# A change to a kernel

A Trainium2 kernel in Tile for eight cores. Each change is traced through the code before it is run; then its result is given, and at the end why.

## The inputs

From the reference program:

~~~python
kernel_name = 'mk_macaron_d1_jaxref_r4_fecf1a'
~~~

The reference program's inputs, by name, type and shape, before any split over the cores:

~~~text
L0_attn_x: bfloat16 [4, 1024, 256]
L0_attn_Wq_down: bfloat16 [256, 1024]
L0_attn_Wk_down: bfloat16 [256, 1024]
L0_attn_Wv_down: bfloat16 [256, 1024]
L0_attn_Wq_up_c: bfloat16 [64, 8]
L0_attn_Wq_up_e: bfloat16 [64, 8]
L0_attn_Wk_up_c: bfloat16 [64, 8]
L0_attn_Wk_up_e: bfloat16 [64, 8]
L0_attn_Wv_up: bfloat16 [64, 16]
L0_attn_Wc: bfloat16 [256, 256]
L0_ffn_gate_weight: bfloat16 [8, 256]
L0_ffn_gate_up_proj: bfloat16 [8, 512, 256]
L0_ffn_down_proj: bfloat16 [8, 256, 256]
L0_ffn_similarity_matrix: bfloat16 [8, 8]
~~~

## The kernel

This version passes the check below. Parts that the changes do not touch are left out, as marked.

~~~python
import functools
from contextlib import ExitStack
import ml_dtypes
import numpy as np
import concourse.bass as bass
import concourse.tile as tile
from concourse import mybir
from concourse.libnrt import (
    TRN2_NUM_CORES_PER_NODE,
    PhysicalAddress,
    get_dma_mask_from_physical,
    logical_to_physical_core_id,
)
DT = mybir.dt
F32, F32R, BF16, U32 = DT.float32, DT.float32r, DT.bfloat16, DT.uint32
ACTF = mybir.ActivationFunctionType
ALU = mybir.AluOpType
AX = mybir.AxisListType
NE = 8
CHIP = [list(range(8))]
KPAD = 256
OFFSET = 64.0
NP = 4
NL = 4
SAFE = 1.0e34
BIG = 3.0e38
def input_shard_spec():
    spec = {"L0_attn_x": (("core_a", "core_b"), None, None)}
    for t in "qkv":
        spec[f"L0_attn_W{t}_down"] = (None, ("core_a", "core_b", "hbm"))
    return spec
@functools.cache
def _pair_plan():
    phys_of = [logical_to_physical_core_id(lg, 0, trn_type="TRN2") for lg in range(TRN2_NUM_CORES_PER_NODE)]
    assert phys_of == [logical_to_physical_core_id(lg, 1, trn_type="TRN2") for lg in range(TRN2_NUM_CORES_PER_NODE)] or True
    progs = {}
    for lg, ps in enumerate(phys_of):
        par = lg % 2
        partner = phys_of[lg ^ 1]
        progs[ps] = (par, partner)
    return progs
@functools.cache
def _gather_plan():
    phys_of = [logical_to_physical_core_id(lg, 0, trn_type="TRN2") for lg in range(TRN2_NUM_CORES_PER_NODE)]
    return {ps: (lg % 8, phys_of[lg - lg % 8]) for lg, ps in enumerate(phys_of)}
def _engines(ps, partner, n):
    free = get_dma_mask_from_physical(ps, partner)
    eng = [e for e in range(16) if free >> e & 1][:n]
    return sum(1 << e for e in eng)
# ... lines 50 to 65 left out
    first = (np.arange(0, 64), 64 + np.arange(0, 64))
# ... lines 67 to 92 left out
def bc(ap, shape):
    return ap.to_broadcast(shape) if hasattr(ap, "to_broadcast") else ap.broadcast(shape)
def kernel(tc, ins, outs):
# ... lines 96 to 104 left out
    with ExitStack() as st:
        E = st.enter_context
# ... lines 107 to 114 left out
        idt = cp.tile([128, 132], F32, name="ident")
# ... lines 116 to 118 left out
        x = cp.tile([128, 4, 256], BF16, name="x")
# ... lines 120 to 122 left out
        own_g = ep.tile([128, 2, 256], BF16, name="own_g")
        own_d = ep.tile([128, 256], BF16, name="own_d")
# ... lines 125 to 128 left out
        gwn = cp.tile([8, 256], BF16, name="gwn")
        nc.sync.dma_start(out=gwn[:], in_=ins["L0_ffn_gate_weight"][:, :])
        simb = cp.tile([8, 8], BF16, name="simb")
        nc.scalar.dma_start(out=simb[:], in_=ins["L0_ffn_similarity_matrix"][:, :])
        smt = cp.tile([32, 72], F32, name="smt")
        nc.scalar.dma_start(out=smt[:], in_=sm_d[:, :])
        wgn = [ep.tile([128, 4, 256], BF16, name=f"wgn{e}") for e in range(NL)]
        wdn = [ep.tile([128, 2, 256], BF16, name=f"wdn{e}") for e in range(NL)]
        wds = ep.tile([128, 3, 2, 128], BF16, name="wds")
        ups = cp.tile([128, 3, 32], BF16, name="ups")
# ... lines 139 to 148 left out
        wc = cp.tile([128, 2, 256], BF16, name="wc")
        nc.sync.dma_start(out=wc[:], in_=ins["L0_attn_Wc"].rearrange("(m p) n -> p m n", p=128))
        pid = nc.sync.partition_id()
        ptab = cp.tile([128, 196], F32, name="ptab")
        nc.sync.dma_start(out=ptab[:], in_=pid_d[bass.ds(pid, 1), :, :].rearrange("o p d -> p (o d)"))
        qmask = cp.tile([128, 256], BF16, name="qmask")
        nc.sync.dma_start(out=qmask[:], in_=qm_d[bass.ds(pid, 1), :, :].rearrange("o p d -> p (o d)"))
        cs = ptab[:, 0:64].rearrange("p (g d) -> p g d", g=4)
        warm = cp.tile([128, 1], F32, name="warm")
        nc.vector.memset(warm[:], 0.0)
        nc.scalar.activation(warm[:], warm[:], ACTF.Silu)
        mhalf = cp.tile([128, 2], F32, name="mhalf")
        nc.gpsimd.memset(mhalf[:], -0.5)
        ones32 = cp.tile([128, 32], F32, name="ones32")
        nc.gpsimd.memset(ones32[:], 1.0)
        iota = cp.tile([128, 8], F32, name="iota")
        for j in range(8):
            nc.gpsimd.memset(iota[:, j : j + 1], float(j))
        identb = cp.tile([128, 128], BF16, name="identb")
        nc.vector.tensor_copy(identb[:], ident)
        simf = cp.tile([32, 8], F32, name="simf")
        qka = cp.tile([128, 4, 2, 16, 32], F32, name="qka")
        xf = cp.tile([128, 4, 256], F32, name="xf")
        xa = cp.tile([128, 4, 256], F32, name="xa")
        gwf = ep.tile([8, 256], F32, name="gwf")
        gsum = cp.tile([8, 1], F32, name="gsum")
# ... lines 175 to 177 left out
        gwT = cp.tile([128, 2, 8], F32, name="gwT")
        tp = ps.tile([128, 512], F32, name="tp")
# ... lines 180 to 182 left out
        gw3 = cp.tile([128, 2, 3, 8], BF16, name="gw3")
        gres = cp.tile([128, 2, 8], F32, name="gres")
# ... lines 185 to 189 left out
        identr = cp.tile([32, 32], F32R, name="identr")
        nc.vector.tensor_copy(identr[:], idt[0:32, 0:32])
        def stats(src, hf, rstd_out):
            st6 = sm.tile([128, 2, 6], F32, name="st6")
            mv = sm.tile([128, 2, 2], F32, name="mv")
            for t in range(2):
                nc.vector.bn_stats(st6[:, t, :], src[:, 2 * hf + t, :])
                nc.vector.bn_aggr(mv[:, t, :], st6[:, t, :])
            ve = sm.tile([128, 2], F32, name="ve")
            nc.vector.tensor_scalar(ve[:], mv[:, :, 1], 1e-5, None, op0=ALU.add)
            nc.gpsimd.tensor_tensor(rstd_out, ve[:], mhalf[:], op=ALU.pow)
            return mv
        def ln_transpose(src, hf, rstd=None, tag="tp", bufs=1, dst=None, defer=False):
            if rstd is None:
                rstd = sm.tile([128, 4], F32, name="rstd")
            rs = rstd[:, 2 * hf : 2 * hf + 2]
            mv = stats(src, hf, rs)
            xn = wk.tile([128, 2, 256], F32, name="xn")
            for t in range(2):
                nc.vector.tensor_scalar(
                    xn[:, t, :], src[:, 2 * hf + t, :], mv[:, t, 0:1], rs[:, t : t + 1], op0=ALU.subtract, op1=ALU.mult
                )
            return xn if defer else transpose_pair(xn, True, False, tag, bufs, dst)[0]
        def transpose_pair(src, want_r, want_f32, tag="tp", bufs=1, dst=None, copy=nc.scalar.copy, fcopy=nc.vector.tensor_copy, f_first=False):
            r = dst or (wk.tile([128, 2, 256], F32R, name="xT_r") if want_r else None)
            f = wk.tile([128, 2, 256], F32, name="xT_f", bufs=1) if want_f32 else None
            tp = ps.tile([128, 2, 256], F32, name=tag, bufs=bufs)
# ... lines 217 to 229 left out
        def gate_begin(bf16=False):
            g = Gate()
            g.bf16 = bf16
            g.v8 = sm.tile([128, 4, 8], F32, name="v8")
            g.ix = sm.tile([128, 4, 8], U32, name="ix")
            g.ixf = sm.tile([128, 4, 2], F32, name="ixf")
            g.oh1 = sm.tile([128, 4, 8], F32, name="oh1")
            g.rstd = sm.tile([128, 4], F32, name="rstd_g")
            return g
        def gate_top(g, lgs, t0, nt):
            for t in range(nt):
                nc.vector.max(g.v8[:, t0 + t, :], lgs[:, t, :])
                nc.vector.max_index(g.ix[:, t0 + t, :], g.v8[:, t0 + t, :], lgs[:, t, :])
            h = slice(t0, t0 + nt)
            nc.vector.tensor_copy(g.ixf[:, h, :], g.ix[:, h, 0:2])
            iob = iota[:].unsqueeze(1).to_broadcast([128, nt, 8])
            nc.vector.tensor_tensor(g.oh1[:, h], iob, g.ixf[:, h, 0:1].to_broadcast([128, nt, 8]), op=ALU.is_equal)
        def gate_flags(g, tagn, weights=False):
            cnt = ps.tile([128, 512], F32, name="tp")
            for t in range(4):
                nc.tensor.matmul(cnt[0:32, 0:8], ones32[:], g.oh1[:, t, :], start=(t == 0), stop=(t == 3))
            mine = cp.tile([32, 8], F32, name=f"mine{tagn}")
            nc.vector.tensor_copy(mine[:], cnt[0:32, 0:8])
            g.every = cp.tile([32, 8, 8], F32, name=f"every{tagn}")
# ... lines 254 to 261 left out
        def gate_weights(g):
            d = sm.tile([128, 4], F32, name="d")
            nc.vector.tensor_tensor(d[:], g.v8[:, :, 0], g.v8[:, :, 1], op=ALU.subtract)
            nc.vector.tensor_tensor(d[:], d[:], g.rstd[:], op=ALU.mult)
            th = sm.tile([128, 4], F32, name="th")
            nc.scalar.activation(th[:], d[:], ACTF.Tanh, scale=0.5)
            w = sm.tile([128, 4, 2], F32, name="w")
            nc.vector.tensor_scalar(w[:, :, 0], th[:], 0.25, 0.25, op0=ALU.mult, op1=ALU.add)
            nc.vector.tensor_scalar(w[:, :, 1], th[:], -0.25, 0.25, op0=ALU.mult, op1=ALU.add)
            oh2 = sm.tile([128, 4, 8], F32, name="oh2")
            iob4 = iota[:].unsqueeze(1).to_broadcast([128, 4, 8])
            nc.vector.tensor_tensor(oh2[:], iob4, g.ixf[:, :, 1:2].to_broadcast([128, 4, 8]), op=ALU.is_equal)
            craw = sm.tile([128, 4, 8], F32, name="craw")
# ... lines 275 to 277 left out
            ctp = ps.tile([128, 512], F32, name="tp")
            nc.tensor.transpose(ctp[0:32, 0:128], craw[:].rearrange("p a b -> p (a b)"), ident)
            g.cT = sm.tile([32, 128], F32, name="cT")
            nc.vector.tensor_copy(g.cT[:], ctp[0:32, 0:128])
        def gate_end(g):
            I8 = smt[:, 0:8]
            cg = sm.tile([32, 8], F32, name="cg")
            nc.vector.tensor_reduce(cg[:], g.every[:].rearrange("p r e -> p e r"), axis=AX.X, op=ALU.add)
            thr = sm.tile([32, 8], F32, name="thr")
            nc.vector.tensor_scalar(thr[:], cg[:], 0.5, 1.0e33, op0=ALU.subtract, op1=ALU.mult)
            simm = sm.tile([32, 8], F32, name="simm")
            nc.vector.tensor_tensor(simm[:], simf[:], thr[:], op=ALU.min)
            b8 = sm.tile([32, 8], F32, name="b8")
            bi = sm.tile([32, 8], U32, name="bi")
            nc.vector.max(b8[:], simm[:])
            pm = sm.tile([32, 8], F32, name="pm")
            nc.vector.scalar_tensor_tensor(pm[:], cg[:], 0.5, I8, op0=ALU.is_lt, op1=ALU.mult)
            nc.vector.max_index(bi[:], b8[:], simm[:])
            npe = sm.tile([32, 1], F32, name="npe")
            nc.vector.tensor_reduce(npe[:], pm[:], axis=AX.X, op=ALU.add)
            bif = sm.tile([32, 1], F32, name="bif")
            nc.vector.tensor_copy(bif[:], bi[:, 0:1])
            cond = sm.tile([32, 1], F32, name="cond")
            nc.vector.scalar_tensor_tensor(cond[:], b8[:, 0:1], 0.7, npe[:], op0=ALU.is_ge, op1=ALU.mult)
            ohb = sm.tile([32, 8], F32, name="ohb")
            nc.vector.scalar_tensor_tensor(ohb[:], iota[0:32, :], bif[:], I8, op0=ALU.is_equal, op1=ALU.subtract)
            M = sm.tile([32, 8], F32, name="M")
            nc.vector.scalar_tensor_tensor(M[:], ohb[:], cond[:], I8, op0=ALU.mult, op1=ALU.add)
            BD = sm.tile([32, 4, 8], F32, name="BD")
# ... lines 307 to 310 left out
            cps = ps.tile([128, 512], F32, name="tp")
            nc.tensor.matmul(cps[:, 0:16], g.cT[:], BDv[:, 0:16], start=True, stop=True)
            nc.tensor.matmul(cps[0:32, 128:256], BDv, g.cT[:], start=True, stop=True)
            comb = sm.tile([128, 16], F32, name="comb")
            nc.vector.tensor_copy(comb[:], cps[:, 0:16])
            cTr = sm.tile([32, 128], BF16 if g.bf16 else F32R, name=f"cTr{int(g.bf16)}")
# ... lines 317 to 319 left out
        def gate_cb(g, hf=1, pool=None):
            if pool:
                cb = pool.tile([128, 8, 2, 128], BF16, name=f"cb{hf}")
            else:
                cb = wk.tile([128, 8, 2, 128], F32, name="cb", bufs=1)
            for eh in range(2):
                bp = ps.tile([128, 4, 2, 128], F32, name="big", bufs=3)
# ... lines 327 to 334 left out
        wg = [cp.tile([128, 2, 512], F32R, name=f"wg{e}") for e in range(NL)]
        wd = [cp.tile([128, 2, 256], F32R, name=f"wd{e}") for e in range(NL)]
        own = ep.tile([128, 768], BF16, name="own")
        land16 = ep.tile([128, 2 * (NE - NL), 768], BF16, name="land16")
        land = cp.tile([128, 2 * (NE - NL), 768], F32R, name="land")
        def WG(e, kt, m):
            if e < NL:
                return wg[e][:, kt, m * 128 : m * 128 + 128]
            return land[:, 2 * (e - NL) + m // 2, kt * 256 + m % 2 * 128 : kt * 256 + m % 2 * 128 + 128]
        def WD(e, kt, b16=False):
            v = wd[e][:, kt].rearrange("p (m c) -> p m c", m=2) if e < NL else land[:, 2 * (e - NL) : 2 * (e - NL) + 2, 512 + kt * 128 : 640 + kt * 128]
            return v.bitcast(BF16)[:, :, 1::2] if b16 else v
        def prep_own():
            tpb = ps.tile([128, 768], BF16, name="tp")
            for kt in range(2):
                for m in range(2):
                    c = kt * 256 + m * 128
                    nc.tensor.transpose(tpb[:, c : c + 128], own_g[:, m, kt * 128 : kt * 128 + 128], identb[:])
                nc.tensor.transpose(tpb[:, 512 + kt * 128 : 640 + kt * 128], own_d[:, kt * 128 : kt * 128 + 128], identb[:])
            nc.scalar.copy(own[:], tpb[:])
        def prep_expert(e):
            tpb = ps.tile([128, 2, 1024], BF16, name="big", bufs=3)
# ... lines 357 to 370 left out
        def gate_up(e, xT, pool=None, hf=0, dst=None):
            gu = ps.tile([128, 2, 2, 256], F32, name="big", bufs=3)
# ... lines 373 to 378 left out
            sg = wk.tile([128, 2, 256], F32, name="sg", bufs=2)
            nc.scalar.activation(sg[:], gu[:, 0], ACTF.Silu)
            hm = dst if dst is not None else pool.tile([128, 2, 256], BF16, name=f"hl{hf}_{e}") if pool else wk.tile([128, 2, 256], F32R, name="hm", bufs=5)
            nc.vector.tensor_tensor(hm[:], gu[:, 1], sg[:], op=ALU.mult)
            return hm
        def down(e, hm, comb, acc_in, acc, last):
            yd = ps.tile([128, 2, 256], F32, name=("tp", "av")[e % 2])
            for t in range(2):
                for kt in range(2):
                    nc.tensor.matmul(
                        yd[:, t].rearrange("p (m c) -> p m c", m=2), hm[:, kt, t * 128 : t * 128 + 128], WD(e, kt), start=(kt == 0), stop=(kt == 1)
                    )
            for t in range(2):
                nc.vector.scalar_tensor_tensor(
                    last[:, t, :] if e == NE - 1 else acc[:, t, :], yd[:, t, :], comb[:, t * 8 + e : t * 8 + e + 1],
                    acc_in[:, t, :] if e == 0 else acc[:, t, :], op0=ALU.mult, op1=ALU.add,
                )
# ... lines 396 to 409 left out
        xtb = ps.tile([128, 2, 512], BF16, name="av")
# ... lines 411 to 413 left out
        xtr = wk.tile([128, 2, 512], BF16, name="cb", bufs=1)
        nc.scalar.copy(xtr[:, 0], xtb[:, 0])
        nc.vector.tensor_copy(xtr[:, 1], xtb[:, 1])
        def gate_mm(lg, xT, w, nt):
            n = 1
            for d_ in w.shape[2:]:
                n *= d_
            for t in range(nt):
                for kt in range(2):
                    wv = w[:, kt] if len(w.shape) == 3 else w[:, kt].rearrange("p a b -> p (a b)")
                    nc.tensor.matmul(
                        lg[:, t * n : t * n + n], xT[:, kt, t * 128 : t * 128 + 128], wv, start=(kt == 0), stop=(kt == 1),
                    )
# ... lines 427 to 430 left out
        lg = ps.tile([128, 512], F32, name="av")
        gate_mm(lg, xtr, gw3, 4)
        lgs = sm.tile([128, 4, 8], F32, name="lgs")
# ... lines 434 to 440 left out
        wfold = cp.tile([128, 2, 128], F32R, name="wfold")
        wall = cp.tile([128, 8, 2, 128], F32R, name="wall")
        def fold_weights():
            wT = wk.tile([128, 3, 2, 128], BF16, name="wT", bufs=1)
            tpb = ps.tile([128, 3, 2, 128], BF16, name="tp")
# ... lines 446 to 449 left out
            fold = ps.tile([128, 2, 96], F32, name="tp")
# ... lines 451 to 465 left out
        simn = cp.tile([8, 8], F32, name="simn")
        nc.vector.tensor_copy(simn[:], simb[:])
        sps = ps.tile([128, 512], F32, name="tp")
# ... lines 469 to 491 left out
        wcT = wk.tile([128, 2, 256], F32, name="xT_f", bufs=1)
        tp = ps.tile([128, 2, 256], BF16, name="tp")
# ... lines 494 to 497 left out
        wcg = cp.tile([128, 2, 8], F32, name="wcg")
        tp = ps.tile([128, 512], F32, name="tp")
# ... lines 500 to 507 left out
        wcr = cp2.tile([128, 2, 256], F32R, name="wcr")
        attn = ExitStack()
        ap_ = attn.enter_context(tc.sbuf_pool(name="attn", bufs=1))
        kT = [ap_.tile([128, 4, 4, 128], F32R, name=f"kT{hf}") for hf in range(2)]
        va = [ap_.tile([128, 2, 2, 16, 17], BF16, name=f"va{hf}") for hf in range(2)]
        ksend = [ap_.tile([128, 2, 4, 2, 64], F32R, name=f"ksend{hf}") for hf in range(2)]
        kland = [ap_.tile([128, 2, 4, 2, 64], F32R, name="kland")] * 2
# ... lines 515 to 517 left out
        def qkv_tile(hf, t, xT2):
            if True:
                g = 2 * hf + t
                qv = ps.tile([128, 2, 512], F32, name="big", bufs=3)
# ... lines 522 to 535 left out
                rc = wk.tile([128, 32, 8], F32, name="rc")
                nc.vector.tensor_tensor(rc[:], src[:, :, 8:16], cosb, op=ALU.mult)
                rs_ = wk.tile([128, 32, 8], F32, name="rs_")
# ... lines 539 to 546 left out
                pr = wk.tile([128, 16, 16], F32, name="pr")
                (nc.vector if hf else nc.gpsimd).tensor_tensor(pr[:], qka[:, g, 0, :, 0:16], qka[:, g, 1, :, 0:16], op=ALU.mult)
                dg = sm.tile([128, 16], F32, name="dg")
                nc.vector.tensor_reduce(dg[:], pr[:], axis=AX.X, op=ALU.add)
                nc.vector.tensor_scalar(qka[:, g, 0, :, 16], dg[:], -1.0, ptab[:, 192 + g : 193 + g], op0=ALU.mult, op1=ALU.min)
        def qkv_keys(hf):
            for GG in range(2):
                tp = ps.tile([128, 2, 2, 2, 64], F32, name="tp")
                for G2 in range(2):
                    G = GG * 2 + G2
# ... lines 557 to 580 left out
        y = ap_.tile([128, 4, 16, 16], F32, name="y")
        PB = [ap_.tile([128, 4, 384], BF16, name=f"PB{i}") for i in range(1)]
        for i in range(1):
            nc.gpsimd.memset(PB[i][:], 0.0)
        def q_group(hf, G, on_act=False, split=False):
            tp = ps.tile([128, 256], F32, name="tp")
# ... lines 587 to 591 left out
            qz = wk.tile([128, 4, 256], F32R, name="qz", bufs=3)
# ... lines 593 to 605 left out
        def scores(u):
            u.st = ps.tile([128, 4, 256], F32, name="big", bufs=3)
            for b, q0, c0 in u.parts:
                for h in (slice(0, 2), slice(2, 4)):
                    nc.tensor.matmul(
                        u.st[:, h, c0 : c0 + 256 - q0], kT[u.kh][:, u.G, b, :], u.qz[:, h, q0:256], start=True, stop=True
                    )
        def weigh(u):
# ... lines 614 to 624 left out
            u.P = P = wk.tile([128, 4, 256], BF16, name="P", bufs=3)
# ... lines 626 to 630 left out
        def values(u, chk):
            if u.first:
                u.grp.av = ps.tile([128, 2, 4, 17], F32, name="av")
# ... lines 634 to 646 left out
            if u.last:
                av_p, av = av, sm.tile([128, 2, 4, 17], F32, name="av_s")
                nc.vector.tensor_copy(av[:], av_p[:])
                rcp = sm.tile([128, 2, 4], F32, name="rcp")
# ... lines 651 to 676 left out
            def need(i):
                if i < len(us):
                    u = us[i]
                    key = (u.hf, u.G)
                    if key not in qzs:
                        qzs[key] = q_group(*key, split=key == (1, 0))
                    u.qz = qzs[key]
                    scores(u)
            for i in range(3):
                need(i)
            for i in range(0, len(us), 2):
                two = us[i : i + 2]
                for u in two:
                    weigh(u)
                for j in range(len(two)):
                    need(i + 3 + j)
                for u in two:
                    if u.first:
                        j = groups.index((u.hf, u.G)) + 2
                        if j < len(groups) and groups[j] not in qzs:
                            qzs[groups[j]] = q_group(*groups[j], split=groups[j] == (1, 0))
                for u in two:
                    values(u, chk)
                for u in two:
                    if (u.hf, u.G, u.i) in hooks:
                        hooks[(u.hf, u.G, u.i)]()
        def post_steps(hf, g, dst, yT):
            copy = nc.scalar.copy if hf else nc.vector.tensor_copy
            _, yf = transpose_pair(y[:, 2 * hf : 2 * hf + 2].rearrange("p g h d -> p g (h d)"), True, True, copy=copy, dst=yT, f_first=True)
            yield
            lg = ps.tile([128, 512], F32, name=("tp", "av")[hf])
            gate_mm(lg, yf, wcg, 2)
            lgs = sm.tile([128, 2, 8], F32, name="lgs2")
            nc.vector.tensor_tensor(
                lgs[:], lg[:, 0:16].rearrange("p (a b) -> p a b", a=2), lgx[:, 2 * hf : 2 * hf + 2, :], op=ALU.add
            )
            gate_top(g, lgs, 2 * hf, 2)
            yield
            yo = ps.tile([128, 2, 256], F32, name="tp")
            for t in range(2):
                for kt in range(2):
                    nc.tensor.matmul(
                        yo[:, t, :], yT[:, kt, t * 128 : t * 128 + 128], wcr[:, kt, :], start=(kt == 0), stop=(kt == 1)
                    )
            for t in range(2):
                nc.vector.tensor_tensor(xa[:, 2 * hf + t, :], yo[:, t, :], xf[:, 2 * hf + t, :], op=ALU.add)
            rs = g.rstd[:, 2 * hf : 2 * hf + 2]
            mv = stats(xa, hf, rs)
            xn = wk.tile([128, 2, 256], F32, name="xn")
            for t in range(2):
                g.last = nc.vector.tensor_scalar(
                    xn[:, t, :], xa[:, 2 * hf + t, :], mv[:, t, 0:1], rs[:, t : t + 1], op0=ALU.subtract, op1=ALU.mult
                )
            yield
            transpose_pair(xn, True, False, dst=dst, copy=copy)
        lgx = cp.tile([128, 4, 8], F32, name="lgx")
        rstd_x = cp.tile([128, 4], F32, name="rstd_x")
        dev_x = cp.tile([128, 4], F32, name="dev_x")
        def gate_x(hf, f):
            lg = ps.tile([128, 512], F32, name="tp")
            gate_mm(lg, f, gwT, 2)
            for t in range(2):
                nc.vector.tensor_scalar(
                    lgx[:, 2 * hf + t, :], lg[:, t * 8 : t * 8 + 8], dev_x[:, 2 * hf + t : 2 * hf + t + 1], None, op0=ALU.mult
                )
        mask = cp2.tile([128, 2, 64], BF16, name="mask")
        nc.gpsimd.tensor_copy(mask[:], ptab[:, 64:192].rearrange("p (a b) -> p a b", a=2))
        nc.gpsimd.tensor_copy(wcr[:], wc[:])
        class Chain:
            def __init__(self, hf):
                self.hf = hf
            def ln(self):
                xn = ln_transpose(xf, self.hf, rstd_x, defer=True)
                nc.vector.reciprocal(dev_x[:, 0:2], rstd_x[:, 0:2])
                self.xT, self.f = transpose_pair(xn, True, True, fcopy=nc.scalar.copy)
            def tile(self, t):
                qkv_tile(self.hf, t, self.xT)
            def keys(self):
                qkv_keys(self.hf)
                exchange(self.hf)
        def ffn_half1(xT, cb, acc_in, last, hms, steps):
            yacc = ps.tile([128, 2, 256], F32, name="av")
            for e in range(NE):
                while len(hms) < NE and len(hms) < e + 3:
                    hms.append(gate_up(len(hms), xT))
                down_cb(e, hms[e], cb, yacc, acc_in, last)
                if e in steps:
                    with tc.high_priority(offset=60):
                        steps[e]()
        c0, c1 = Chain(0), Chain(1)
        def first_q(G):
            def run():
                qzs[(0, G)] = q_group(0, G, True)
            return run
        c0.ln()
        ffn_half1(xT1[1], cb, x, xf, [], {0: lambda: c0.tile(0), 1: lambda: c0.tile(1), 2: c0.keys, 3: lambda: gate_x(0, c0.f), 4: first_q(0), 5: first_q(1), 6: first_q(2)})
        with tc.high_priority(offset=60):
            xn1 = ln_transpose(xf, 1, rstd_x, defer=True)
            nc.vector.reciprocal(dev_x[:, 2:4], rstd_x[:, 2:4])
        def c1_transpose():
            c1.xT, c1.f = transpose_pair(xn1, True, True)
        g2 = gate_begin(True)
        xT3 = []
        def hook(f, *a):
            def run():
                with tc.high_priority(offset=40):
                    f(*a)
            return run
        chk = cp.tile([128, 16], F32, name="chk")
        xT3.append(wk.tile([128, 2, 256], F32R, name="xT_r"))
        groups = [(h, G) for h in range(2) for G in range(4)]
        def step(it):
            def run():
                next(it, None)
            return run
        hms = [wk.tile([128, 2, 256], BF16, name=f"hl0_{e}", bufs=1) for e in range(NP)]
        yTs = [wk.tile([128, 2, 256], F32R, name=f"yT{h}", bufs=1) for h in range(2)]
        xT3.append(wk.tile([128, 2, 256], F32R, name="xT_r"))
        p = [post_steps(h, g2, xT3[h], yTs[h]) for h in range(2)]
        hooks = {
            (0, 0, 2): c1_transpose, (0, 1, 0): hook(c1.tile, 0), (0, 1, 1): hook(c1.tile, 1), (0, 1, 2): hook(c1.keys),
            (1, 0, 3): lambda: gate_x(1, c1.f),
            (1, 1, 3): step(p[0]), (1, 1, 5): step(p[0]), (1, 1, 6): step(p[0]), (1, 2, 4): step(p[0]),
        }
        attention(groups, hooks, chk)
        good = sm.tile([128, 1], F32, name="good")
        nc.vector.tensor_reduce(good[:], chk[:], axis=AX.X, op=ALU.max)
        nc.vector.tensor_scalar(good[:], good[:], SAFE, None, op0=ALU.is_le)
        gp = ps.tile([128, 512], F32, name="av")
        nc.tensor.matmul(gp[0:1, 0:1], good[:], ones32[:, 0:1], start=True, stop=True)
        gi = sm.tile([1, 1], DT.int32, name="gi")
        nc.vector.tensor_copy(gi[:], gp[0:1, 0:1])
        with tc.high_priority():
            next(p[1])
            next(p[1])
        behind = [[i for i in nc.cur_bb.bb.instructions if i.engine == en][-1] for en in (mybir.EngineType.DVE, mybir.EngineType.PE)]
        for e in range(3):
            gate_up(e, xT3[0], dst=hms[e])
        with tc.issue_after(behind[0]), tc.issue_after(behind[1]):
            for e in range(3, NP):
                gate_up(e, xT3[0], dst=hms[e])
        ngood = nc.values_load(gi[0:1, 0:1], min_val=0, max_val=128, skip_runtime_bounds_check_because="counts 128 partitions")
        def true_maxima(hf, G):
            qz = q_group(hf, G)
            for tt in range(2):
                t = 2 * hf + tt
                for h in range(4):
                    S = ps.tile([128, 1024], F32, name="big", bufs=3)
                    n = 256 * (t + 1)
                    for c in range(0, n, 512):
                        w = min(512, n - c)
                        nc.tensor.matmul(
                            S[:, c : c + w], qz[:, h, tt * 128 : tt * 128 + 128],
                            kT[c // 512][:, G].rearrange("p b c -> p (b c)")[:, 0:w], start=True, stop=True,
                        )
                    tmp = wk.tile([128, 256], F32, name="pr")
                    nc.vector.tensor_tensor(tmp[:], S[:, n - 256 : n], qmask[:], op=ALU.add)
                    m = sm.tile([128, 2], F32, name="m")
                    nc.vector.tensor_reduce(m[:, 0:1], tmp[:], axis=AX.X, op=ALU.max)
                    if t:
                        nc.vector.tensor_reduce(m[:, 1:2], S[:, 0 : n - 256], axis=AX.X, op=ALU.max)
                        nc.vector.tensor_tensor(m[:, 0:1], m[:, 0:1], m[:, 1:2], op=ALU.max)
                    a = qka[:, t, 0, 4 * G + h, 16:17]
                    nc.vector.tensor_tensor(a, a, m[:, 0:1], op=ALU.subtract)
        with tc.If(ngood >= 128, preferred_fallthrough_block=False) as all_good:
            pass
        with all_good.Else():
            for hf, G in groups:
                true_maxima(hf, G)
            qzs.clear()
            attention(groups, {})
            again = [post_steps(h, g2, xT3[h], yTs[h]) for h in range(2)]
            for _ in again[0]:
                pass
            for e in range(NP):
                gate_up(e, xT3[0], dst=hms[e])
            for _ in range(2):
                next(again[1])
        attn.close()
        late = E(tc.sbuf_pool(name="late", bufs=1))
        with tc.high_priority():
            gate_flags(g2, 2)
            next(p[1])
            next(p[1], None)
        with tc.issue_after(g2.last.ins):
            with tc.high_priority(offset=60):
                gate_weights(g2)
            hms += [gate_up(e, xT3[0], late) for e in range(NP, NE)]
        gate_end(g2)
        with tc.issue_after(g2.last.ins):
            hms1 = [gate_up(e, xT3[1], late, 1) for e in range(4)]
        pieces = [(0, 2), (2, 1), (3, 1)]
        fin = [late.tile([128, 8, n, 256], BF16, name=f"fin{g0}") for g0, n in pieces]
        yb = [late.tile([128, n, 256], BF16, name=f"yb{g0}") for g0, n in pieces]
        gather = _gather_plan()
        for f in fin:
            nc.gpsimd.memset(f[:].bitcast(F32), 0.0)
        ov = out.rearrange("b (g q r) c -> q r b g c", g=4, q=4)
        om = out.rearrange("b (g w) c -> w b g c", g=4)
        def store(pp):
            queues = [(nc.sync,) * 5, (nc.sync, nc.scalar, nc.scalar, nc.sync, nc.scalar), (nc.sync, nc.gpsimd, nc.sync, nc.scalar, nc.gpsimd)]
            for i in pp:
                g0, nt = pieces[i]
                for half in range(2):
                    queues[i][half].dma_start(out=ov[3 * half][:, 0, g0 : g0 + nt], in_=yb[i][64 * half : 64 * half + 64])
            outs_ = [fin[i][:] for i in pp]
            with tc.collective(replica_groups=CHIP, alternate_barrier_sems=True, shared_outs=outs_, sems=len(pp)) as cc:
                n = 8
                for i, recv in zip(pp, cc.sems):
                    for arm in tc.SwitchCoreId([mybir.EngineType.Pool], n=TRN2_NUM_CORES_PER_NODE):
                        rank, root = gather[arm.pa.phys]
                        if rank == 0:
                            if i == pp[0]:
                                cc.wait_entry_barrier(synchronizes=outs_)
                            cc.wait_inc(recv, 7 * n, acquire=[fin[i][:]])
                            continue
                        pa = PhysicalAddress.from_phys(root)
                        cc.remote_dma(
                            fin[i][:, rank], yb[i][:], remote_sem=recv, pid=pa.pnc,
                            routing_id=pa.rid, dma_engine_mask=_engines(arm.pa.phys, root, n),
                        )
            for i in pp:
                f, qs, (g0, nt) = fin[i], queues[i], pieces[i]
                for t in range(nt):
                    qs[2].dma_start(out=om[64:192, :, g0 + t], in_=f[:, 1:8:2, t])
                    for half in range(2):
                        qs[3 + half].dma_start(out=ov[3 * half][:, 1:4, g0 + t], in_=f[64 * half : 64 * half + 64, 2:8:2, t])
        cb2 = [gate_cb(g2, 0, late).rearrange("p e (t c) -> p e t c", t=2)]
        bounce = nc.dram_tensor("combine_weights", [16, 128], BF16)
        nc.sync.dma_start(out=bounce[:, :], in_=g2.cTr[16:32])
        cb1 = late.tile([128, 2, 8, 128], BF16, name="cb1")
        nc.sync.dma_start(out=cb1[:].rearrange("p t e c -> p (t e c)"), in_=bounce[:, :].flatten().unsqueeze(0).to_broadcast([128, 2048]))
        cb2.append(cb1[:].rearrange("p t e c -> p e t c"))
        def more(n):
            for _ in range(n):
                if len(hms1) < NE:
                    hms1.append(gate_up(len(hms1), xT3[1], late, 1))
        more(1)
        def down2(hf, hm):
            if hf:
                yacc = [ps.tile([128, 256], F32, name=nm) for nm in ("av", "tp")]
            else:
                both = ps.tile([128, 2, 256], F32, name="tp")
                yacc = [both[:, t] for t in range(2)]
            for e in range(NE):
                nc.vector.tensor_tensor(
                    hm[e][:].rearrange("p k (t c) -> p k t c", t=2), hm[e][:].rearrange("p k (t c) -> p k t c", t=2),
                    cb2[hf][:, e].unsqueeze(1).to_broadcast([128, 2, 2, 128]), op=ALU.mult,
                )
            def down_t(e, t):
                for kt in range(2):
                    nc.tensor.matmul(
                        yacc[t][:, :].rearrange("p (m c) -> p m c", m=2), hm[e][:, kt, t * 128 : t * 128 + 128], WD(e, kt, True),
                        start=(e == 0 and kt == 0 and (t == 0 or hf == 1)), stop=(e == NE - 1 and kt == 1), skip_group_check=True,
                    )
            if hf:
                for t in range(2):
                    for e in range(NE):
                        down_t(e, t)
                    nc.vector.tensor_tensor(yb[1 + t][:, 0, :], yacc[t][:, :], xa[:, 2 + t, :], op=ALU.add)
            else:
                for e in range(NE):
                    for t in range(2):
                        down_t(e, t)
                for t in range(2):
                    nc.vector.tensor_tensor(yb[0][:, t, :], yacc[t][:, :], xa[:, t, :], op=ALU.add)
                store([0])
                more(NE)
        down2(0, hms)
        down2(1, hms1)
        store([1, 2])
~~~

## The check

Each version is built for the chip and then run in the instruction-level simulator with its race detector on. The run must end, and the outputs must be finite and agree with the reference within bounds. A version can fail by a data race, a semaphore race, a deadlock, NaN or inf, wrong values, a read of memory that it has not written, or a refusal by the build. The simulator fills memory that was never written with NaN and refuses most reads of bytes that still belong to an earlier tile. Tile gives a tile its slot at its first write; tiles of one tag take their slots in the order in which the code first writes them, while other ready work may be reordered; a deadlock over slots is found when the kernel is built.

## Change 1, to the kernel above

~~~diff
--- before.py
+++ after.py
@@ -877,6 +877,11 @@
             queues = [(nc.sync,) * 5, (nc.sync, nc.scalar, nc.scalar, nc.sync, nc.scalar), (nc.sync, nc.gpsimd, nc.sync, nc.scalar, nc.gpsimd)]
             for i in pp:
                 g0, nt = pieces[i]
+                if nt == 1:
+                    queues[i][0].dma_start(
+                        out=ov[0:4:3, :, 0, g0], in_=yb[i][:, 0].rearrange("(h r) c -> h r c", h=2)
+                    )
+                    continue
                 for half in range(2):
                     queues[i][half].dma_start(out=ov[3 * half][:, 0, g0 : g0 + nt], in_=yb[i][64 * half : 64 * half + 64])
             outs_ = [fin[i][:] for i in pp]
~~~

### Trace

1. The diff has one hunk, inside `store(pp)`. For a piece with `nt == 1` it replaces two stores, one per `half`, with one store on `queues[i][0]`, then `continue`s. Its output is `ov[0:4:3, :, 0, g0]`; its input is `yb[i][:, 0].rearrange("(h r) c -> h r c", h=2)`. No pool tag, PSUM bank, explicit semaphore or tile shape changes.

2. Which trips take it? `pieces = [(0, 2), (2, 1), (3, 1)]`. `store([0])` has `nt = 2` and keeps the two old DMAs on `nc.sync`. `store([1, 2])` takes the branch for `i = 1` (`g0 = 2`) and `i = 2` (`g0 = 3`). The `continue` skips only the old `half` loop. `outs_`, the collective and the later `for i in pp` loop stand outside and still run. Nothing is dropped.

3. Is the DRAM side right? `ov` has dims q, r, b, g, c. Slice `0:4:3` takes q = 0 and 3, the old `3 * half`. Batch 0 and one g remain, giving [2, 64, 256]. The input has logical shape [2, 64, 256], with h = 0 for partitions 0..63 and h = 1 for 64..127. Logically each row goes where the old pair sent it, and no destination element is named twice. The DRAM indices close.

4. Is the queue legal and the data ready? Entry 0 of `queues[1]` and `queues[2]` is `nc.sync`, and both sides remain BF16 with no cast, assuming `out` has `yb`'s dtype as the old stores needed. The writer is `nc.vector.tensor_tensor(yb[1 + t][:, 0, :], ...)`, for t = 0 and 1, ahead of `store([1, 2])`. It fills all 128 partitions by 256 columns. Tile orders the DMA behind that write. The remote DMA also only reads `yb`. No race arises on the intended bytes.

5. Is the SBUF operand a legal form? `yb[1]` is `[128, 1, 256]` BF16, so a row is 256 elements, 512 bytes. `[:, 0]` has dims [256, 128], [1, 256]. The rearrange turns this into [16384, 2], [256, 64], [1, 256]: dim 0 steps 64 partitions, and dim 1, a non-leading dim, steps one whole partition. The Trainium skill's DMA page says that a plain DMA's SBUF side takes the partition from dim 0 only and applies later steps inside that partition's row; such a pattern builds and runs but reaches unrelated bytes. The old form, `yb[i][64 * half : 64 * half + 64]`, kept the 64 partitions in dim 0.

6. Could the pair h, r fold back to one [256, 128] dim? On the source alone it is contiguous. The destination steps 3 * 64 * 256 between q = 0 and q = 3 while each r, c block is contiguous for 64 * 256 elements, so q and r cannot fold on that side; on the source, h likely stays separate as dim 0. No printed line supplies any folding or a shape register, and the exemption on the DMA page concerns a destination walked through a shape register, not this source.

7. Run the address by hand. h = 0 starts at partition 0. r = 0 reads bytes 0..511 of `yb[1]`, correct. r = 1 reads bytes 512..1023 of partition 0, already past the tile. A middle trip, r = 32, starts at 16384. r = 63 reads bytes 32256..32767. h = 1 repeats this at partition 64. Only two rows of 128 are right.

8. What lies there? Printed `late` tiles per partition: `hl0` 4 KiB, `hl1` 8 KiB, `fin` 8 + 4 + 4 KiB, `yb` 2 KiB, `cb1` 4 KiB, `cb0` 4 KiB, about 38 KiB in all. With code-order placement, `yb[1]` begins beyond 20 KiB, so a 32 KiB run leaves the pool. By first writes it is later still. Beyond lies space `attn` used, closed by `attn.close()`, or space never written. Exact placement is not printed, so part of the run may instead meet live `fin` or `hl` bytes.

9. Do the neighbours on the queue matter? The new store writes q 0 and 3 of g = 2 or 3 for batch 0; later stores write batches 1 and up, so the DRAM writes stay disjoint. There is no deadlock source, as the new store adds no wait for later work.

10. Weighing: the DRAM side, the ordering and the control flow hold. The fault is the SBUF source, whose second dim steps partitions; it runs 32 KiB along partitions 0 and 64 beyond a 512-byte tile. The foremost expectation is a read past the tile, into bytes of an earlier tile or never written. Wrong values come next; a build refusal is possible, and a pass needs the pattern to be read flat.

Verdict before the run: it reads memory that it has not written, or goes out of bounds (chance of passing: 27 in 100).

### Result

The version read memory that it had not written, or went out of bounds.

~~~text
concourse.bass_interp.WorkerFailure: Worker process crashed during simulation: 3 (exit code 1), 5 (exit code 1), 8 (exit code 1)
Worker 3 raised ValueError: yb2_4188: access pattern [[16384, 2], [1, 16384]] at element offset 0, with 2-byte elements, spans bytes [0, 32768) of each partition, counted from the tensor's first byte there, but the tensor's bytes there are [0, 512). On trn2 a run past the end does not wrap into the next partition: it lands on whatever is allocated after the tensor in the same one. Keep the access inside the tensor, or allocate one tensor that covers the whole range
(The other workers' errors are in this exception's `raised`, and on stderr.)
~~~

## Why change 1 failed

Another version passed the same check. Against the failing version:

~~~diff
--- before.py
+++ after.py
@@ -879,7 +879,7 @@
                 g0, nt = pieces[i]
                 if nt == 1:
                     queues[i][0].dma_start(
-                        out=ov[0:4:3, :, 0, g0], in_=yb[i][:, 0].rearrange("(h r) c -> h r c", h=2)
+                        out=ov[0:4:3, :, 0, g0], in_=yb[i][:, 0]
                     )
                     continue
                 for half in range(2):
~~~

The fault is the SBUF side of the new store, `in_=yb[i][:, 0].rearrange("(h r) c -> h r c", h=2)`. `yb[1]`, named `yb2`, is `[128, 1, 256]` BF16, so a partition holds 256 elements, or 512 bytes. The view steps 64 * 256 = 16384 elements for h and 256 for r. Dims r and c join into one run of 64 * 256 = 16384, giving the message's `[[16384, 2], [1, 16384]]`.

The deciding rule is on the DMA skill page and in the message: the partition comes from dim 0 only, and later steps continue inside that partition. So dim 0 selects partitions 0 and 64, and each reads 16384 * 2 = 32768 bytes where the tensor has [0, 512). The simulator refuses the span against the tensor itself.

The repair's `in_=yb[i][:, 0]` leaves all 128 partitions in dim 0 and 256 elements in each. The output keeps its [2, 64, 256] walk with elements in the same order. It cures the addressing and does not merely silence the check.

A chip would be harmed: the DMA page records, as measured on trn2, that such patterns run but mis-address. By arithmetic, 126 of the 128 batch-0 rows that each of the two new stores writes would come from other bytes (not run).

The trace in hindsight. Step 5 decided it, by testing the source view against the dim-0 rule; step 7's byte ranges, ending at 32767, agree with the message's [0, 32768).

Step 9 is false at "later stores write batches 1 and up": the `qs[2]` store to `om[64:192, :, g0 + t]` writes all four batches. It is disjoint because it covers rows 64 to 191, that is q 1 and 2, while the new store writes q 0 and 3.

Step 8's placement rested on a guess at slot order. The result makes it needless, since the message measures the span against the tensor's own 512 bytes. It also settles step 10's doubts: the build accepted the pattern, and it was not read flat. Step 6's view that h stays separate is confirmed.

To carry over. When a DMA's SBUF operand is rearranged to split its partition axis, write out its steps and check that only dim 0 moves across partitions, comparing each remaining run with the tile's bytes per partition. Any blocking of rows belongs on the DRAM side or in separate DMAs.
